# A change to a kernel

A Trainium2 kernel in raw Bass. Each change is traced through the code before it is run; then its result is given, and at the end why.

## The inputs

From the reference program:

~~~python
kernel_name = 'mk_lm_tower_d2_tok_ids1024_r4_63945b'
~~~

The reference program's inputs, by name, type and shape:

~~~text
x: int32 [16, 128]
L0_tok_domain_map: int32 [50257]
L0_tok_emb_table: float32 [50257, 256]
L0_tok_W_exp: float32 [8, 32, 256]
L0_tok_W_proj: float32 [8, 256, 32]
L0_attn_W_dq: float32 [128, 256]
L0_attn_W_uq: float32 [256, 128]
L0_attn_W_dkv: float32 [128, 256]
L0_attn_W_uk: float32 [256, 128]
L0_attn_W_uv: float32 [256, 128]
L0_attn_W_o: float32 [256, 256]
L0_ffn_gate_w: float32 [256, 8]
L0_ffn_gate_b: float32 [8]
L0_ffn_expert_w: float32 [8, 256, 256]
L0_ffn_expert_b: float32 [8, 256]
L1_attn_conv_w: float32 [256, 4]
L1_attn_in_w: float32 [64, 256]
L1_attn_in_b: float32 [64]
L1_attn_dt_w: float32 [16, 256]
L1_attn_dt_b: float32 [16]
L1_attn_tr_w: float32 [64, 16]
L1_attn_out_w: float32 [256, 64]
L1_attn_out_b: float32 [256]
L1_ffn_w_gate: float32 [704, 256]
L1_ffn_w_up: float32 [704, 256]
L1_ffn_w_down: float32 [256, 704]
~~~

## The kernel

This version passes the check below. Parts that the changes do not touch are left out, as marked.

~~~python
import concourse.bass as bass
from concourse import mybir
from contextlib import ExitStack
F32 = mybir.dt.float32
BF16 = mybir.dt.bfloat16
I32 = mybir.dt.int32
ALU = mybir.AluOpType
ACT = mybir.ActivationFunctionType
AX = mybir.AxisListType
SEQS = 16
T = 128
D = 256
KD = D // 128
DOMAINS = 8
EXPAND = 32
LATENT = 128
HEADS = 16
HS = D // HEADS
GROUP = 32
QUARTERS = 4
HPQ = HEADS // QUARTERS
EXPERTS = 8
EPQ = EXPERTS // QUARTERS
STATE = 64
RANK = 16
TAPS = 4
INNER = 704
KI = 6
BLOCK = 16
LN_EPS = 1e-5
THRESHOLD = 0.1
MASKED = -1e30
PAIRS = SEQS // 2
EXPONENT_BITS = 0x7F800000
HALF_BIT = 0x00400000
MAGIC = float(2 ** 22)
GU_TILES = 2 * INNER // 128
FIRST_PIECE = 24
FIRST_COPY = 116
DRIVE_STEPS = 16
TIE_DOWN = 1.0 + 2.0 ** -22
def tower(nc, ids, domain_map, emb_table, w_expand, w_project, w_dq, w_uqT, w_dq_rows, w_dkv,
# ... lines 43 to 45 left out
    with ctx:
        def sb(name, shape, dt=F32):
            return ctx.enter_context(nc.sbuf_tensor(name, shape, dt))
        def sem(name):
            return ctx.enter_context(nc.semaphore(name))
        def sems(name, count):
            return [sem(f"{name}{k}") for k in range(count)]
# ... lines 53 to 58 left out
        ident = sb("ident", [128, 128])
# ... lines 60 to 64 left out
        wexp_sb = sb("wexp_sb", [128, KD, D])
        wproj_sb = sb("wproj_sb", [128, KD, D])
# ... lines 67 to 100 left out
        xT = sb("xT", [128, 2, KD, T])
        e_tok = sb("e_tok", [T, 2, D])
        eT = sb("eT", [128, 2, KD, T])
# ... lines 104 to 108 left out
        v_aug = sb("v_aug", [T, 2, HEADS, HS + 1])
        neg_max = sb("neg_max", [T, 2, HEADS])
        probs = sb("probs", [T, 2, HEADS, T])
        probsT = sb("probsT", [T, 2, HEADS, T])
# ... lines 113 to 115 left out
        n2T = sb("n2T", [128, 2, KD, T])
# ... lines 117 to 145 left out
        psum = ctx.enter_context(nc.psum_tensor("psum", [128, 8, 512], F32))
        pq = psum[:, 0:4, :]
        pback = [psum[:, 4 + u, :] for u in (0, 1)]
        pfront = [psum[:, 6 + u, :] for u in (0, 1)]
# ... lines 150 to 167 left out
        baseT_done, xT_ready = sem("baseT_done"), sem("xT_ready")
        expand_done, masked = sem("expand_done"), sem("masked")
        maskT_done, eT_ready = sem("maskT_done"), sem("eT_ready")
        proj_done, h1_done = sem("proj_done"), sem("h1_done")
# ... lines 172 to 177 left out
        v_done, v_ready = sem("v_done"), sem("v_ready")
        s_done, s_max, p_ready = sems("s_done", 4), sems("s_max", 4), sems("p_ready", 4)
        pt_done, pt_ready = sems("pt_done", 4), sems("pt_ready", 4)
        y_done, y_rsum, y_scaled, h2_done = sem("y_done"), sem("y_rsum"), sem("y_scaled"), sem("h2_done")
        xn2T_done, n2T_ready = sem("xn2T_done"), sem("n2T_ready")
# ... lines 183 to 191 left out
        delta_done, d_stored = sem("delta_done"), sem("d_stored")
# ... lines 193 to 202 left out
        block = ctx.enter_context(nc.Block())
        def head_of(g, j):
            return HPQ * QUARTERS // 2 * (j // 2) + 2 * g + j % 2
        def wait(eng, s, value):
            if isinstance(value, int) and value <= 0:
                return
            eng.wait_ge(s, value)
        def wait_apart(eng, s, value):
            if not isinstance(value, int):
                eng.wait_ge(s, 1)
            eng.wait_ge(s, value)
        def counts(eng, i):
            if isinstance(i, int):
                return 2 * i, [2 * i + 1, 2 * i + 2]
            return eng.snap(2 * i), [eng.snap(2 * i + 1), eng.snap(2 * i + 2)]
        def count(eng, i, u, ahead=0):
            return 2 * i + u + ahead + 1 if isinstance(i, int) else eng.snap(2 * i + (u + ahead + 1))
        def over_steps(eng, step):
            step(0, 0, 4)
            step(0, 1, 4)
            with eng.Fori(1, PAIRS - 2) as i:
                step(i, 0, 4)
                step(i, 1, 4)
            step(PAIRS - 2, 0, 3)
            step(PAIRS - 2, 1, 2)
            step(PAIRS - 1, 0, 1)
            step(PAIRS - 1, 1, 0)
        def flat_of(tensor):
            return tensor[:] if len(tensor.shape) == 2 else tensor[:].rearrange("p k n -> p (k n)")
        def later(eng, n, by):
            return n + by if isinstance(n, int) else eng.snap(n + by)
        def seq(tensor, i, u):
            if isinstance(i, int):
                return tensor[:, 2 * i + u, :]
            return tensor[:, bass.ds(2 * i + u, 1), :].rearrange("p s d -> p (s d)")
        def over_pairs(eng, body):
            body(-1, front=True, back=False)
            body(0, front=True, back=True)
            with eng.Fori(1, PAIRS - 1) as i:
                body(i, front=True, back=True)
            body(PAIRS - 1, front=False, back=True)
# ... lines 244 to 267 left out
        ATTENTION_LOADS = 10
# ... lines 269 to 293 left out
        def _(pool):
            def gather(pair):
                for b in (2 * pair, 2 * pair + 1):
                    for dst, table in ((hidden[:, b, :], emb_table), (dom_i[:, b:b + 1], domain_map)):
                        pool.indirect_dma_start(
                            out=dst, out_offset=None, in_=table,
                            in_offset=bass.IndirectOffsetOnAxis(ap=ids_sb[:, b:b + 1], axis=0)
                        ).then_inc(gathered[min(pair, 2)], 16)
            pool.wait_ge(ids_loaded, 16)
            gather(0)
            pool.memset(ident[:], 1.0).then_inc(pool_set, 1)
            pool.memset(ident_bf[:], 1.0).then_inc(pool_set, 1)
            pool.memset(causal_bf[:], 0.0).then_inc(pool_set, 1)
# ... lines 307 to 315 left out
            pool.affine_select(out=causal_bf[:], in_=causal_bf[:], compare_op=ALU.is_ge, fill=MASKED,
                               base=0, pattern=[[0, HPQ], [-1, 128]], channel_multiplier=1).then_inc(masks_set, 1)
            def rstd_of(k, u, n):
                pool.wait_ge(ln_aggr[k], n)
                pool.tensor_tensor(rstd[:, k, u, :], meanvar[:, k, u, 1:2], ln_eps_col[:],
                                   ALU.add).then_inc(ln_eps[k], 1)
                pool.wait_ge(ln_eps[k], n)
                pool.tensor_tensor(rstd[:, k, u, :], rstd[:, k, u, :], minus_half[:],
                                   ALU.pow).then_inc(ln_rstd[k], 1)
            def body(i, front, back):
# ... lines 326 to 328 left out
                if front:
                    if isinstance(i, int):
                        pool.wait_ge(gathered[i + 1], 64)
                    for u in (0, 1):
                        wait(pool, baseT_done, fbefore)
                        pool.tensor_copy(x_tok[:, u, :], seq(hidden, i + 1, u)).then_inc(base_copied, 1)
                if not back:
# ... lines 336 to 377 left out
            def states(i, u, n):
                wait(pool, outp_done, later(pool, n, -2))
                g, p = ((x[:, :, 2 * i + u] if isinstance(i, int)
                         else x[:, :, bass.ds(2 * i + u, 1)].rearrange("p t s -> p (t s)"))
                        for x in (gated_all, proj_all))
                pool.tensor_tensor(stT[0:STATE, u, :], g, p, ALU.add).then_inc(st_ready, 1)
            def rescale(values, scales, dst, given, n):
                v3, d3 = (x.rearrange("p (b e) -> p b e", e=BLOCK) for x in (values, dst))
                pool.tensor_tensor(d3, v3, scales.unsqueeze(2).to_broadcast(list(v3.shape)),
                                   ALU.mult).then_inc(given, 1)
            def x_rescaled(u, n):
                pool.wait_ge(qx[8], n)
                wait(pool, xqT_done, later(pool, n, -2))
                rescale(xa[:, u, :], xsc[:, u, 1, :], xq[:, u, :], qx[9], n)
            def h_rescaled(u, n):
                pool.wait_ge(qh[8], n)
                wait(pool, hqT_done[1], later(pool, n, -2))
                rescale(hm[:, u, :], hsc[:, u, 1, :], hq[:, u, :], qh[9], n)
            pool.wait_ge(silu_done, T)
# ... lines 397 to 405 left out
            def step(i, u, left):
                if left >= 3:
                    rstd_of(3, 1 - u, count(pool, i, u, 3))
                if left >= 4:
                    states(i + 2, u, count(pool, i, u, 4))
                if left >= 2:
                    x_rescaled(u, count(pool, i, u, 2))
                h_rescaled(u, count(pool, i, u))
            over_steps(pool, step)
        @block.tensor
        def _(pe):
            mm = nc.tensor.matmul
            pe.wait_ge(a_weights, 16 * ATTENTION_LOADS)
            for k in range(KD):
                last = mm(pfront[0][:, 0:LATENT], wuq_sb[:, k, :], wuk_sb[:, k, :],
                          start=(k == 0), stop=(k == KD - 1))
            last.then_inc(prep_pe, 1)
            for k in range(KD):
                last = mm(pback[0][:, 0:D], wuv_sb[:, k, :], woT_sb[:, k, :],
                          start=(k == 0), stop=(k == KD - 1))
            last.then_inc(prep_pe, 1)
            pe.wait_ge(prep_copied, 1)
            mm(pfront[1][:, 0:D], uk_prod[:], wdqr_sb[:], start=True, stop=True).then_inc(prep_pe, 1)
            pe.wait_ge(masks_set, 3)
            def transposes(bank, src, rows=T, chunks=KD):
                for k in range(chunks):
                    last = nc.tensor.transpose(bank[:, k * 128:k * 128 + rows], src[:, k * 128:(k + 1) * 128],
                                               ident[:])
                return last
            def body(i, front, back):
                before, n = counts(pe, i) if back else (None, None)
                fbefore, fn = counts(pe, i + 1) if front else (None, None)
                def scores(u):
                    for g in range(QUARTERS):
                        if u == 0:
                            wait(pe, moe_read[g], before)
                        else:
                            pe.wait_ge(p_ready[g], n[0])
                        if g == 0:
                            pe.wait_ge(q_ready, n[u])
                            pe.wait_ge(k_ready, n[u])
                        for j in range(HPQ):
                            last = mm(pq[:, g, j * T:(j + 1) * T], qT[g * GROUP:(g + 1) * GROUP, u, j // 2, :],
                                      kT[g * GROUP:(g + 1) * GROUP, u, j % 2, j // 2, :], start=(j == 0),
                                      stop=False, skip_group_check=True)
                        last = mm(pq[:, g, :], ident_bf[:], causal_bf[:].rearrange("p h q -> p (h q)"),
                                  start=False, stop=True, skip_group_check=True)
                        last.then_inc(s_done[g], 1)
                def attend(u):
                    def transpose_quarter(g):
                        pe.wait_ge(p_ready[g], n[u])
                        if u == 0:
                            pe.wait_ge(p_ready[g], n[1])
                        else:
                            pe.wait_ge(pt_ready[g], n[0])
                        for j in range(HPQ):
                            last = nc.tensor.transpose(pq[:, g, j * T:(j + 1) * T], probs[:, u, HPQ * g + j, :],
                                                       ident[:])
                        last.then_inc(pt_done[g], 1)
                    def values_quarter(g):
                        pe.wait_ge(pt_ready[g], n[u])
                        if g == 0:
                            pe.wait_ge(v_ready, n[u])
                            wait(pe, d_stored, before)
                        for j in range(HPQ):
                            h = head_of(g, j)
                            last = mm(pback[u][:, h * (HS + 1):(h + 1) * (HS + 1)], probsT[:, u, HPQ * g + j, :],
                                      v_aug[:, u, h, :], start=True, stop=True)
                        return last
                    transpose_quarter(0)
                    transpose_quarter(1)
                    for g in range(QUARTERS):
                        if g + 2 < QUARTERS:
                            transpose_quarter(g + 2)
                        last = values_quarter(g)
                    last.then_inc(y_done, 1)
                def gate_input(u):
                    if isinstance(i, int) and 2 * i + u == 0:
                        pe.wait_ge(a_rest, 16 * (len(a_loads) - ATTENTION_LOADS))
                    pe.wait_ge(ln_norm[1], n[u])
                    transposes(pback[u], n2_tok[:, u, :]).then_inc(xn2T_done, 1)
                def gate(u):
                    pe.wait_ge(n2T_ready, n[u])
                    mm(pback[u][:, 0:EXPERTS], ones_row[:], gateb_sb[:], start=True, stop=False)
                    for k in range(KD):
                        last = mm(pback[u][:, 0:EXPERTS], n2T[:, u, k, :], gatew_sb[:, k, :],
                                  start=False, stop=(k == KD - 1))
                    last.then_inc(gate_done, 1)
                def experts(u, g):
                    if u == 0:
                        pe.wait_ge(pt_ready[g], n[1])
                    else:
                        pe.wait_ge(moe_read[g], n[0])
                    for k in range(KD):
                        last = mm(pq[:, g, :], n2T[:, u, k, :],
                                  expw_sb[:, k, EPQ * g:EPQ * (g + 1), :].rearrange("p e n -> p (e n)"),
                                  start=(k == 0), stop=(k == KD - 1))
                    last.then_inc(moe_done[g], 1)
                def gate_transposed(u):
                    pe.wait_ge(w_ready, n[u])
                    nc.tensor.transpose(pback[u][0:EXPERTS, 0:T], g_w[:, u, :], ident[:]).then_inc(wT_done, 1)
                def expert_bias(u):
                    pe.wait_ge(wT_ready, n[u])
                    mm(pback[u][:, 0:D], wT[:, u, :], expb_sb[:], start=True, stop=True).then_inc(bias_done, 1)
                def recurrence_transposed(u):
                    pe.wait_ge(ln_norm[2], n[u])
                    transposes(pback[u], n3_tok[:, u, :]).then_inc(xn3T_done, 1)
                def recurrence_inputs(u):
                    if isinstance(i, int) and 2 * i + u == 0:
                        pe.wait_ge(dve_set, 6)
                    pe.wait_ge(n3T_ready, n[u])
                    now = [(TAPS - 1, k) for k in range(KD)]
                    steps = [now[0]] + [(j, k) for j in range(TAPS - 1) for k in range(KD)] + [now[1]]
                    for x, (j, k) in enumerate(steps):
                        m = STATE + RANK if j == TAPS - 1 else STATE
                        last = mm(pback[u][0:m, 0:T], intap[:, j, k, 0:m], n3T[:, u, k, j:j + T],
                                  start=(x == 0), stop=(x == len(steps) - 1), skip_group_check=True)
                    last.then_inc(in_done, 1)
                def delta(u):
                    pe.wait_ge(dt_ready, n[u])
                    pe.wait_ge(p_stored, n[u])
                    mm(pback[u][0:STATE, 0:T], trw_sb[STATE:, :], dt_act[STATE:, u, :],
                       start=True, stop=True).then_inc(delta_done, 1)
                def heads(u, ready, w, x, done):
                    pe.wait_ge(ready, fn[u])
                    for c in range(KD):
                        last = mm(pfront[u][:, c * T:(c + 1) * T], w[:, c * 128:(c + 1) * 128], x,
                                  start=True, stop=True)
                    last.then_inc(done, 1)
                def values(u):
                    pe.wait_ge(k_ready, fn[u])
                    mm(pfront[u][:, 0:D], latT[:, u, 1, :], veff_sb[:], start=True, stop=True).then_inc(v_done, 1)
                if front:
                    for u in (0, 1):
                        pe.wait_ge(base_copied, fn[u])
                        wait(pe, v_ready, fbefore)
                        transposes(pfront[u], x_tok[:, u, :]).then_inc(baseT_done, 1)
                if back:
                    scores(0)
                if front:
                    for u in (0, 1):
                        pe.wait_ge(xT_ready, fn[u])
                        for k in range(KD):
                            last = mm(pfront[u][:, 0:D], xT[:, u, k, :], wexp_sb[:, k, :],
                                      start=(k == 0), stop=(k == KD - 1))
                        last.then_inc(expand_done, 1)
                if back:
                    scores(1)
                if front:
                    for u in (0, 1):
                        pe.wait_ge(masked, fn[u])
                        transposes(pfront[u], e_tok[:, u, :]).then_inc(maskT_done, 1)
                if back:
                    attend(0)
                if front:
                    for u in (0, 1):
                        pe.wait_ge(eT_ready, fn[u])
                        for k in range(KD):
                            last = mm(pfront[u][:, 0:D], eT[:, u, k, :], wproj_sb[:, k, :],
                                      start=(k == 0), stop=(k == KD - 1))
                        last.then_inc(proj_done, 1)
                if back:
                    attend(1)
                    gate_input(0)
                if front:
                    for u in (0, 1):
                        pe.wait_ge(ln_norm[0], fn[u])
                        transposes(pfront[u], n_tok[:, u, :]).then_inc(xnT_done, 1)
                if back:
                    gate(0)
                    experts(0, 0)
                    experts(0, 1)
                    experts(0, 2)
                    gate_transposed(0)
                    gate_input(1)
                    experts(0, 3)
                    expert_bias(0)
                    gate(1)
                if front:
                    for u in (0, 1):
                        pe.wait_ge(nT_ready, fn[u])
                        for half_no, w in enumerate((wdq_sb, wdkv_sb)):
                            for k in range(KD):
                                last = mm(pfront[u][:, half_no * T:(half_no + 1) * T], w[:, k, :], nT[:, u, k, :],
                                          start=(k == 0), stop=(k == KD - 1))
                        last.then_inc(lat_done, 1)
                if back:
                    experts(1, 0)
                    experts(1, 1)
                    experts(1, 2)
                    gate_transposed(1)
                    recurrence_transposed(0)
                    experts(1, 3)
                    expert_bias(1)
                    recurrence_inputs(0)
# ... lines 601 to 624 left out
            for m in range(GU_TILES):
                bank = job % QUARTERS
                if job >= QUARTERS:
                    pe.wait_ge(wt_copied, job - QUARTERS + 1)
                for k in range(KD):
                    last = nc.tensor.transpose(pq[:, bank, k * 128:(k + 1) * 128],
                                               wgu_raw[:, m, k * 128:(k + 1) * 128], ident[:])
                last.then_inc(wt_pe, 1)
                job += 1
            pe.wait_ge(w_fp4, 2)
            for k in range(KI):
                bank = job % QUARTERS
                pe.wait_ge(wt_copied, job - QUARTERS + 1)
                rows = min(128, INNER - 128 * k)
                for m in range(KD):
                    last = nc.tensor.transpose(pq[0:rows, bank, m * 128:(m + 1) * 128],
                                               wd_raw[:, m, k * 128:k * 128 + rows], ident[:])
                last.then_inc(wt_pe, 1)
                job += 1
            pe.wait_ge(wt_copied, job)
            def outp(u, n):
                pe.wait_ge(st_ready, n)
                if isinstance(n, int) and n <= 3:
                    wait(pe, h4_done, n - 1)
                else:
                    pe.wait_ge(xqT_ready, later(pe, n, -2))
                mm(poutp, stT[:, u, :], outw_sb[:], start=True, stop=True).then_inc(outp_done, 1)
            def x_transposed(u, n, outputs):
                pe.wait_ge(qx[9], n)
                pe.wait_ge(h4_done, outputs)
                transposes(pxT, xq[:, u, :]).then_inc(xqT_done, 1)
            def gate_up(u, n):
                pe.wait_ge(xqT_ready, n)
                for c in range(3):
                    c0, c1 = c * 512, min((c + 1) * 512, 2 * INNER)
                    for k in range(KD):
                        last = mm(pgu[u][:, c0:c1], xqT[:, u, k, :], wguT[:, k, c0:c1],
                                  start=(k == 0), stop=(k == KD - 1))
                last.then_inc(gu_done, 1)
            def down(u, n, between):
# ... lines 665 to 672 left out
                between()
                wait(pe, res_ready, later(pe, n, -1))
                for k in range(KI):
                    rows = min(128, INNER - 128 * k)
# ... lines 677 to 688 left out
            def step(i, u, left):
                if left >= 1:
                    gate_up(1 - u, count(pe, i, u, 1))
                if left >= 2:
                    x_transposed(u, count(pe, i, u, 2), SEQS if left == 2 else count(pe, i, u, 3))
                down(u, count(pe, i, u), lambda: outp(u, count(pe, i, u, 4)) if left >= 4 else None)
            over_steps(pe, step)
        @block.scalar
        def _(act):
            def copy(dst, src, s, **kw):
                nc.scalar.activation(dst, src, ACT.Copy, **kw).then_inc(s, 1)
            act.wait_ge(prep_pe, 1)
            copy(uk_prod[:], pfront[0][:, 0:LATENT], prep_copied)
            act.wait_ge(prep_pe, 2)
            copy(veff_sb[:], pback[0][:, 0:D], prep_copied)
            act.wait_ge(prep_pe, 3)
            copy(keff_sb[:], pfront[1][:, 0:D], prep_copied)
            act.wait_ge(parity_step, 2)
            def body(i, front, back):
                before, n = counts(act, i) if back else (None, None)
                fbefore, fn = counts(act, i + 1) if front else (None, None)
                def exps(u):
                    for g in range(QUARTERS):
                        act.wait_ge(s_max[g], n[u])
                        if g == 0:
                            wait(act, pt_done[3], before)
                        for j in range(HPQ):
                            h = HPQ * g + j
                            last = nc.scalar.activation(probs[:, u, h, :], pq[:, g, j * T:(j + 1) * T], ACT.Exp,
                                                        bias=neg_max[:, u, h:h + 1])
                        last.then_inc(p_ready[g], 1)
                def probs_out(u, g):
                    act.wait_ge(pt_done[g], n[u])
                    copy(probsT[:, u, HPQ * g:HPQ * (g + 1), :].rearrange("p h q -> p (h q)"),
                         pq[:, g, :], pt_ready[g])
                def gate_input(u):
                    act.wait_ge(xn2T_done, n[u])
                    copy(n2T[:, u].rearrange("p k t -> p (k t)"), pback[u][:, 0:D], n2T_ready)
                def gate(u):
                    act.wait_ge(gate_max, n[u])
                    nc.scalar.activation(g_exp[:, u, :], pback[u][:, 0:EXPERTS], ACT.Exp,
                                         bias=g_small[:, u, 0:1], accum_out=g_small[:, u, 1:2]).then_inc(gate_exp, 1)
                def gate_transposed(u):
                    act.wait_ge(wT_done, n[u])
                    copy(wT[:, u, :], pback[u][0:EXPERTS, 0:T], wT_ready)
                def recurrence_transposed(u):
                    act.wait_ge(xn3T_done, n[u])
                    copy(n3T[:, u, :, TAPS - 1:], pback[u][:, 0:D].rearrange("p (k t) -> p k t", k=KD), n3T_ready)
                def recurrence_inputs(u):
                    act.wait_ge(in_done, n[u])
                    nc.scalar.activation(dt_act[STATE:, u, :], pback[u][STATE:STATE + RANK, 0:T], ACT.Tanh,
                                         bias=dtb_sb[STATE:, :]).then_inc(dt_ready, 1)
                def queries(u):
                    act.wait_ge(q_done, fn[u])
                    copy(qT[:, u].rearrange("p g t -> p (g t)"), pfront[u][:, 0:D], q_ready, scale=HS ** -0.5)
                def keys(u):
                    act.wait_ge(k_done, fn[u])
                    for r in (0, 1):
                        last = nc.scalar.activation(kT[:, u, r].rearrange("p g t -> p (g t)"), pfront[u][:, 0:D],
                                                    ACT.Identity, scale=of_parity[:, r:r + 1])
                    last.then_inc(k_ready, 1)
                if front:
                    for u in (0, 1):
                        act.wait_ge(baseT_done, fn[u])
                        copy(xT[:, u].rearrange("p k t -> p (k t)"), pfront[u][:, 0:D], xT_ready)
                if back:
                    exps(0)
                    exps(1)
                if front:
                    for u in (0, 1):
                        act.wait_ge(maskT_done, fn[u])
                        copy(eT[:, u].rearrange("p k t -> p (k t)"), pfront[u][:, 0:D], eT_ready)
                if back:
                    probs_out(0, 3)
                    for g in range(QUARTERS):
                        probs_out(1, g)
                    gate_input(0)
                if front:
                    for u in (0, 1):
                        act.wait_ge(xnT_done, fn[u])
                        copy(nT[:, u].rearrange("p k t -> p (k t)"), pfront[u][:, 0:D], nT_ready)
                if back:
                    gate(0)
                    gate_transposed(0)
                    gate_input(1)
                    gate(1)
                if front:
                    for u in (0, 1):
                        act.wait_ge(lat_done, fn[u])
                        copy(latT[:, u].rearrange("p k t -> p (k t)"), pfront[u][:, 0:D], lat_ready)
                if back:
                    gate_transposed(1)
                    recurrence_transposed(0)
                    recurrence_inputs(0)
                if front:
                    queries(0)
                    queries(1)
                    keys(0)
                if back:
                    recurrence_transposed(1)
# ... lines 789 to 796 left out
            def x_transposed(u, n):
                act.wait_ge(xqT_done, n)
                copy(xqT[:, u].rearrange("p k t -> p (k t)"), pxT, xqT_ready)
            def silu(u, n):
                act.wait_ge(gu_done, n)
                wait(act, hm_ready, later(act, n, -2))
                nc.scalar.activation(sil[:, u, :], pgu[u][:, 0:INNER], ACT.Silu).then_inc(sil_gate, 1)
            def h_transposed(u, n):
                act.wait_ge(hqT_done[0], n)
                copy(hqT[:, u, 0:4, :].rearrange("p k t -> p (k t)"), pgu[u][:, 0:512], hqT_ready[0])
                act.wait_ge(hqT_done[1], n)
                rows = INNER - 128 * (KI - 1)
                nc.scalar.activation(hqT[:, u, KI - 2, :], pgu[u][:, 512:640], ACT.Copy)
                copy(hqT[0:rows, u, KI - 1, :], pgu[u][0:rows, 640:768], hqT_ready[1])
            x_transposed(0, 1)
            silu(0, 1)
            x_transposed(1, 2)
            def step(i, u, left):
                if left >= 1:
                    silu(1 - u, count(act, i, u, 1))
                if left >= 2:
                    x_transposed(u, count(act, i, u, 2))
                h_transposed(u, count(act, i, u))
            over_steps(act, step)
        @block.vector
        def _(dve):
            V = nc.vector
            def fp4(k, src, tmp, mag, sc, steps, n):
                s3, t3 = (x.rearrange("p (b e) -> p b e", e=BLOCK) for x in (src, tmp))
                def per_block(c):
                    return sc[:, c, :].unsqueeze(2).to_broadcast([s3.shape[0], s3.shape[1], BLOCK])
                if k > 0:
                    dve.wait_ge(steps[k - 1], n)
                if k == 0:
                    V.tensor_reduce(sc[:, 0, :], s3, AX.X, ALU.max, apply_absolute_value=True).then_inc(steps[0], 1)
                elif k == 1:
                    V.tensor_scalar(sc[:, 1, :], sc[:, 0, :], 1.0 / 6.0, 1e-12, ALU.mult,
# ... lines 834 to 847 left out
                elif k == 8:
                    V.tensor_tensor(tmp, tmp, mag, ALU.subtract).then_inc(steps[8], 1)
            V.memset(v_aug[:], 1.0).then_inc(dve_set, 1)
            V.memset(n3T[:], 0.0).then_inc(dve_set, 1)
            V.memset(stT[:], 1.0).then_inc(dve_set, 1)
# ... lines 853 to 861 left out
            def taps():
                dve.wait_ge(a_rest, 16 * (len(a_loads) - ATTENTION_LOADS))
                for j in range(TAPS):
                    for k in range(KD):
                        if j == TAPS - 1:
                            last = V.scalar_tensor_tensor(out=intap[:, j, k, 0:STATE], in0=inw_sb[:, k, :],
                                                          scalar=convw_sb[:, k, j:j + 1], in1=inw_sb[:, k, :],
                                                          op0=ALU.mult, op1=ALU.add)
                        else:
                            last = V.tensor_scalar(intap[:, j, k, 0:STATE], inw_sb[:, k, :],
                                                   convw_sb[:, k, j:j + 1], None, ALU.mult)
                last.then_inc(dve_set, 1)
            def route(part):
                a, b = ((0, 2), (2, 4), (4, SEQS))[part]
                dve.wait_ge(gathered[part], 32 * (b - a))
                if part == 0:
                    dve.wait_ge(pool_set, 5 + DOMAINS)
                V.tensor_copy(dom_f[:, a:b], dom_i[:, a:b]).then_inc(route_step, 1)
                dve.wait_ge(route_step, 2 * part + 1)
                V.tensor_tensor(routed[:, a:b, :], dom_f[:, a:b].unsqueeze(2).to_broadcast([T, b - a, DOMAINS]),
                                dom_no[:].unsqueeze(1).to_broadcast([T, b - a, DOMAINS]),
                                ALU.is_equal).then_inc(route_step, 1)
                dve.wait_ge(route_step, 2 * part + 2)
            def ln_stats_of(k, u, n, x, ready):
                wait_apart(dve, ready, n)
                V.bn_stats(stats[:, k, u, :], x).then_inc(ln_stats[k], 1)
            def ln_aggregate(k, u, n):
                wait_apart(dve, ln_stats[k], n)
                V.bn_aggr(meanvar[:, k, u, :], stats[:, k, u, :]).then_inc(ln_aggr[k], 1)
            def ln_stat(k, u, n, x, ready):
                ln_stats_of(k, u, n, x, ready)
                ln_aggregate(k, u, n)
            def ln_apply(k, u, n, x, dst):
                dve.wait_ge(ln_rstd[k], n)
                V.tensor_scalar(dst, x, meanvar[:, k, u, 0:1], rstd[:, k, u, :], ALU.subtract,
                                ALU.mult).then_inc(ln_norm[k], 1)
            def weight_scales():
                dve.wait_ge(b_weights, 16 * len(b_loads))
                raws = ((wgu_raw, wgu_sc), (wd_raw, wd_sc))
                for raw, sc in raws:
                    V.tensor_reduce(sc[:, 0, :], raw[:].rearrange("p k (b e) -> p (k b) e", e=BLOCK), AX.X,
                                    ALU.max, apply_absolute_value=True).then_inc(w_scales, 1)
                dve.wait_ge(w_scales, 2)
                for raw, sc in raws:
# ... lines 906 to 912 left out
            def body(i, front, back):
                before, n = counts(dve, i) if back else (None, None)
                fbefore, fn = counts(dve, i + 1) if front else (None, None)
                def maxima(u):
                    for g in range(QUARTERS):
                        dve.wait_ge(s_done[g], n[u])
                        V.tensor_reduce(neg_max[:, u, HPQ * g:HPQ * (g + 1)],
                                        pq[:, g, :].rearrange("p (h k) -> p h k", h=HPQ), AX.X, ALU.max,
                                        negate=True).then_inc(s_max[g], 1)
                def probs_out(u, g):
                    dve.wait_ge(pt_done[g], n[u])
                    V.tensor_copy(probsT[:, u, HPQ * g:HPQ * (g + 1), :].rearrange("p h q -> p (h q)"),
                                  pq[:, g, :]).then_inc(pt_ready[g], 1)
                def attention_out(u):
                    yv = pback[u][:, 0:HEADS * (HS + 1)].rearrange("p (h d) -> p h d", h=HEADS)
                    dve.wait_ge(y_done, n[u])
                    V.reciprocal(rsum[:, u, :], yv[:, :, HS]).then_inc(y_rsum, 1)
                    dve.wait_ge(y_rsum, n[u])
                    V.tensor_tensor(y_tok[:, u, :].rearrange("p (h d) -> p h d", h=HEADS), yv[:, :, 0:HS],
                                    rsum[:, u, :].unsqueeze(2).to_broadcast([T, HEADS, HS]),
                                    ALU.mult).then_inc(y_scaled, 1)
                    dve.wait_ge(y_scaled, n[u])
                    V.tensor_tensor(seq(hidden, i, u), seq(hidden, i, u), y_tok[:, u, :], ALU.add).then_inc(h2_done, 1)
                    ln_stat(1, u, n[u], seq(hidden, i, u), h2_done)
                def gate(u):
                    dve.wait_ge(gate_done, n[u])
                    V.tensor_reduce(g_small[:, u, 0:1], pback[u][:, 0:EXPERTS], AX.X, ALU.max,
                                    negate=True).then_inc(gate_max, 1)
                def gate_weights(u):
                    dve.wait_ge(gate_exp, n[u])
# ... lines 943 to 959 left out
                def mix(u):
                    chains = (acc, acc2)
                    dve.wait_ge(w_ready, n[u])
                    for g in range(QUARTERS):
                        dve.wait_ge(moe_done[g], n[u])
                        if g:
                            dve.wait_ge(moe_read[g - 1], n[u])
                        for x in range(EPQ):
                            a, e = chains[x], EPQ * g + x
                            p = pq[:, g, x * D:(x + 1) * D]
                            if g == 0:
                                last = V.tensor_scalar(a[:, u, :], p, g_w[:, u, e:e + 1], None, ALU.mult)
                            else:
                                last = V.scalar_tensor_tensor(out=a[:, u, :], in0=p, scalar=g_w[:, u, e:e + 1],
                                                              in1=a[:, u, :], op0=ALU.mult, op1=ALU.add)
                        last.then_inc(moe_read[g], 1)
                    dve.wait_ge(moe_read[QUARTERS - 1], n[u])
                    V.tensor_tensor(acc[:, u, :], acc[:, u, :], acc2[:, u, :], ALU.add).then_inc(mix_step[0], 1)
                    dve.wait_ge(bias_done, n[u])
                    dve.wait_ge(mix_step[0], n[u])
                    V.tensor_tensor(acc[:, u, :], pback[u][:, 0:D], acc[:, u, :], ALU.add).then_inc(mix_step[1], 1)
                    dve.wait_ge(mix_step[1], n[u])
                    V.tensor_tensor(seq(hidden, i, u), seq(hidden, i, u), acc[:, u, :], ALU.add).then_inc(h3_done, 1)
                    ln_stat(2, u, n[u], seq(hidden, i, u), h3_done)
                def step_major(tensor, u):
                    if isinstance(i, int):
                        return tensor[:, 0:T, 2 * i + u]
                    return tensor[:, 0:T, bass.ds(2 * i + u, 1)].rearrange("p t s -> p (t s)")
                def projected(u):
                    dve.wait_ge(in_done, n[u])
                    V.tensor_scalar(step_major(proj_all, u), pback[u][0:STATE, 0:T], inb_sb[:], None,
                                    ALU.add).then_inc(p_stored, 1)
                def deltas(u):
                    dve.wait_ge(delta_done, n[u])
                    V.tensor_scalar(step_major(delta_all, u), pback[u][0:STATE, 0:T], 1.0, None, ALU.mult).then_inc(d_stored, 1)
                def values(u):
                    dve.wait_ge(v_done, fn[u])
                    V.tensor_copy(v_aug[:, u, :, 0:HS],
                                  pfront[u][:, 0:D].rearrange("p (h d) -> p h d", h=HEADS)).then_inc(v_ready, 1)
                if front and isinstance(i, int) and i < 1:
                    route(i + 1)
                if back:
                    maxima(0)
                if front:
                    for u in (0, 1):
                        dve.wait_ge(expand_done, fn[u])
                        V.tensor_tensor(e_tok[:, u, :].rearrange("p (n e) -> p n e", n=DOMAINS),
                                        pfront[u][:, 0:D].rearrange("p (n e) -> p n e", n=DOMAINS),
                                        seq(routed, i + 1, u).unsqueeze(2).to_broadcast([T, DOMAINS, EXPAND]),
                                        ALU.mult).then_inc(masked, 1)
                if back:
                    maxima(1)
                    for g in range(3):
                        probs_out(0, g)
                    attention_out(0)
                if front:
                    for u in (0, 1):
                        dve.wait_ge(proj_done, fn[u])
                        V.scalar_tensor_tensor(out=seq(hidden, i + 1, u), in0=pfront[u][:, 0:D], scalar=0.1,
                                               in1=seq(hidden, i + 1, u), op0=ALU.mult, op1=ALU.add).then_inc(h1_done, 1)
                        ln_stat(0, u, fn[u], seq(hidden, i + 1, u), h1_done)
                if back:
                    ln_apply(1, 0, n[0], seq(hidden, i, 0), n2_tok[:, 0, :])
                if front:
                    for u in (0, 1):
                        ln_apply(0, u, fn[u], seq(hidden, i + 1, u), n_tok[:, u, :])
                if back:
                    attention_out(1)
                    gate(0)
                    gate_weights(0)
                    ln_apply(1, 1, n[1], seq(hidden, i, 1), n2_tok[:, 1, :])
                    mix(0)
                    gate(1)
                    gate_weights(1)
                    ln_apply(2, 0, n[0], seq(hidden, i, 0), n3_tok[:, 0, :])
                    mix(1)
                    projected(0)
                    ln_apply(2, 1, n[1], seq(hidden, i, 1), n3_tok[:, 1, :])
# ... lines 1038 to 1051 left out
            over_pairs(dve, body)
            dve.wait_ge(d_stored, SEQS)
            dve.wait_ge(p_stored, SEQS)
            V.tensor_copy(u_now[:], delta_all[:, 0, :]).then_inc(u_ready, 1)
            def drive_piece(p):
                a, b = p * DRIVE_STEPS, (p + 1) * DRIVE_STEPS
                V.tensor_tensor(drive[:, a:b, :], proj_all[:, a:b, :], delta_all[:, a + 1:b + 1, :],
                                ALU.add).then_inc(drive_ready, 1)
            def weight_copy(job):
                bank = job % QUARTERS
                dve.wait_ge(wt_pe, job + 1)
                if job < GU_TILES:
                    V.tensor_copy(wguT[:, :, job * 128:(job + 1) * 128],
                                  pq[:, bank, 0:D].rearrange("p (k n) -> p k n", k=KD)).then_inc(wt_copied, 1)
                else:
                    k = job - GU_TILES
                    rows = min(128, INNER - 128 * k)
                    V.tensor_copy(wdT[0:rows, k, :], pq[0:rows, bank, 0:D]).then_inc(wt_copied, 1)
            drive_piece(0)
            pieces = [(wgu_tmp[:, m, :], wgu_mag[:, m, :]) for m in range(GU_TILES)]
            pieces += [(x, y) for x, y in ((wd_tmp[:, c:min(c + D, KD * INNER)], wd_mag[:, c:min(c + D, KD * INNER)])
                                           for c in range(0, KD * INNER, D))]
            for t in range(T):
# ... lines 1075 to 1083 left out
                if 0 <= part < len(pieces):
                    tmp, mag = pieces[part]
                    if not odd:
                        dve.wait_ge(w_scaled, 1 if part < GU_TILES else 2)
                        V.tensor_scalar(mag.bitcast(I32), tmp.bitcast(I32), EXPONENT_BITS, HALF_BIT,
                                        ALU.bitwise_and, ALU.bitwise_or).then_inc(w_bits, 1)
                    else:
                        dve.wait_ge(w_bits, part + 1)
                        V.tensor_scalar(mag, mag, 1.5, MAGIC, ALU.max, ALU.mult).then_inc(w_magic, 1)
            for job in range(GU_TILES, GU_TILES + KI):
                weight_copy(job)
            def add_outp(i, u, n):
                dve.wait_ge(outp_done, n)
                V.tensor_tensor(seq(hidden, i, u), poutp, seq(hidden, i, u), ALU.add).then_inc(h4_done, 1)
            def x_norm(i, u, n):
                wait(dve, qx[9], later(dve, n, -2))
                ln_apply(3, u, n, seq(hidden, i, u), xa[:, u, :])
            def x_fp4(k, u, n):
                if k == 0:
                    dve.wait_ge(ln_norm[3], n)
                fp4(k, xa[:, u, :], xa[:, u, :], xmag[:, u, :], xsc[:, u], qx, n)
            def h_product(u, n):
                dve.wait_ge(sil_gate, n)
                wait(dve, qh[9], later(dve, n, -2))
                V.tensor_tensor(hm[:, u, :], sil[:, u, :], pgu[u][:, INNER:2 * INNER],
                                ALU.mult).then_inc(hm_ready, 1)
            def h_fp4(k, u, n):
                if k == 0:
                    dve.wait_ge(hm_ready, n)
                fp4(k, hm[:, u, :], hm[:, u, :], hmag[:, u, :], hsc[:, u], qh, n)
            def result(i, u, n, stores_before):
                dve.wait_ge(down_done, n)
                wait(dve, stored[u], stores_before)
                V.tensor_tensor(res[:, u, :], pdown, seq(hidden, i, u), ALU.add).then_inc(res_ready, 1)
            def x_stats(i, u, n):
                add_outp(i, u, n)
                ln_stats_of(3, u, n, seq(hidden, i, u), h4_done)
                ln_aggregate(3, u, n)
# ... lines 1122 to 1157 left out
def kernel(**inputs):
# ... lines 1159 to 1195 left out
    for name, a in laid.items():
        a = np.ascontiguousarray(a)
        arrays[f"in_{name}"] = a
        args.append(nc.dram_tensor(f"in_{name}", a.shape, mybir.dt.from_np(a.dtype), kind="ExternalInput").ap())
    args.append(nc.dram_tensor("result", (SEQS, T, D), F32, kind="ExternalOutput").ap())
# ... lines 1201 to 1204 left out
~~~

## The check

Each version is built for the chip and then run in the instruction-level simulator with its race detector on. The run must end, and the outputs must be finite and agree with the reference within bounds. A version can fail by a data race, a semaphore race, a deadlock, NaN or inf, wrong values, a read of memory that it has not written, or a refusal by the build. The simulator fills memory that was never written with NaN and refuses most reads of bytes that still belong to an earlier tile.

## Change 1, to the kernel above

~~~diff
--- before.py
+++ after.py
@@ -451,34 +451,27 @@
                         last = mm(pq[:, g, :], ident_bf[:], causal_bf[:].rearrange("p h q -> p (h q)"),
                                   start=False, stop=True, skip_group_check=True)
                         last.then_inc(s_done[g], 1)
-                def attend(u):
-                    def transpose_quarter(g):
-                        pe.wait_ge(p_ready[g], n[u])
-                        if u == 0:
-                            pe.wait_ge(p_ready[g], n[1])
-                        else:
-                            pe.wait_ge(pt_ready[g], n[0])
-                        for j in range(HPQ):
-                            last = nc.tensor.transpose(pq[:, g, j * T:(j + 1) * T], probs[:, u, HPQ * g + j, :],
-                                                       ident[:])
-                        last.then_inc(pt_done[g], 1)
-                    def values_quarter(g):
-                        pe.wait_ge(pt_ready[g], n[u])
-                        if g == 0:
-                            pe.wait_ge(v_ready, n[u])
-                            wait(pe, d_stored, before)
-                        for j in range(HPQ):
-                            h = head_of(g, j)
-                            last = mm(pback[u][:, h * (HS + 1):(h + 1) * (HS + 1)], probsT[:, u, HPQ * g + j, :],
-                                      v_aug[:, u, h, :], start=True, stop=True)
-                        return last
-                    transpose_quarter(0)
-                    transpose_quarter(1)
-                    for g in range(QUARTERS):
-                        if g + 2 < QUARTERS:
-                            transpose_quarter(g + 2)
-                        last = values_quarter(g)
-                    last.then_inc(y_done, 1)
+                def probs_transposed(u, g):
+                    pe.wait_ge(p_ready[g], n[u])
+                    if u == 0:
+                        pe.wait_ge(p_ready[g], n[1])
+                    else:
+                        pe.wait_ge(pt_ready[g], n[0])
+                    for j in range(HPQ):
+                        last = nc.tensor.transpose(pq[:, g, j * T:(j + 1) * T], probs[:, u, HPQ * g + j, :],
+                                                   ident[:])
+                    last.then_inc(pt_done[g], 1)
+                def attend(u, g):
+                    pe.wait_ge(pt_ready[g], n[u])
+                    if g == 0:
+                        pe.wait_ge(v_ready, n[u])
+                        wait(pe, d_stored, before)
+                    for j in range(HPQ):
+                        h = head_of(g, j)
+                        last = mm(pback[u][:, h * (HS + 1):(h + 1) * (HS + 1)], probsT[:, u, HPQ * g + j, :],
+                                  v_aug[:, u, h, :], start=True, stop=True)
+                    if g == QUARTERS - 1:
+                        last.then_inc(y_done, 1)
                 def gate_input(u):
                     if isinstance(i, int) and 2 * i + u == 0:
                         pe.wait_ge(a_rest, 16 * (len(a_loads) - ATTENTION_LOADS))
@@ -540,40 +533,66 @@
                         pe.wait_ge(base_copied, fn[u])
                         wait(pe, v_ready, fbefore)
                         transposes(pfront[u], x_tok[:, u, :]).then_inc(baseT_done, 1)
+                def expand(u):
+                    pe.wait_ge(xT_ready, fn[u])
+                    for k in range(KD):
+                        last = mm(pfront[u][:, 0:D], xT[:, u, k, :], wexp_sb[:, k, :],
+                                  start=(k == 0), stop=(k == KD - 1))
+                    last.then_inc(expand_done, 1)
+                def masked_transposed(u):
+                    pe.wait_ge(masked, fn[u])
+                    transposes(pfront[u], e_tok[:, u, :]).then_inc(maskT_done, 1)
+                def project(u):
+                    pe.wait_ge(eT_ready, fn[u])
+                    for k in range(KD):
+                        last = mm(pfront[u][:, 0:D], eT[:, u, k, :], wproj_sb[:, k, :],
+                                  start=(k == 0), stop=(k == KD - 1))
+                    last.then_inc(proj_done, 1)
                 if back:
                     scores(0)
-                if front:
-                    for u in (0, 1):
-                        pe.wait_ge(xT_ready, fn[u])
-                        for k in range(KD):
-                            last = mm(pfront[u][:, 0:D], xT[:, u, k, :], wexp_sb[:, k, :],
-                                      start=(k == 0), stop=(k == KD - 1))
-                        last.then_inc(expand_done, 1)
-                if back:
                     scores(1)
-                if front:
-                    for u in (0, 1):
-                        pe.wait_ge(masked, fn[u])
-                        transposes(pfront[u], e_tok[:, u, :]).then_inc(maskT_done, 1)
-                if back:
-                    attend(0)
-                if front:
-                    for u in (0, 1):
-                        pe.wait_ge(eT_ready, fn[u])
-                        for k in range(KD):
-                            last = mm(pfront[u][:, 0:D], eT[:, u, k, :], wproj_sb[:, k, :],
-                                      start=(k == 0), stop=(k == KD - 1))
-                        last.then_inc(proj_done, 1)
-                if back:
-                    attend(1)
+                    probs_transposed(0, 0)
+                    probs_transposed(0, 1)
+                    probs_transposed(0, 2)
+                if front:
+                    expand(0)
+                if back:
+                    probs_transposed(0, 3)
+                    attend(0, 0)
+                    probs_transposed(1, 0)
+                if front:
+                    expand(1)
+                if back:
+                    attend(0, 1)
+                    probs_transposed(1, 1)
+                if front:
+                    masked_transposed(0)
+                if back:
+                    attend(0, 2)
+                    probs_transposed(1, 2)
+                if front:
+                    masked_transposed(1)
+                if back:
+                    attend(0, 3)
+                    probs_transposed(1, 3)
+                if front:
+                    project(0)
+                if back:
+                    attend(1, 0)
+                    attend(1, 1)
+                if front:
+                    project(1)
+                if back:
+                    attend(1, 2)
+                    attend(1, 3)
                     gate_input(0)
+                    experts(0, 0)
                 if front:
                     for u in (0, 1):
                         pe.wait_ge(ln_norm[0], fn[u])
                         transposes(pfront[u], n_tok[:, u, :]).then_inc(xnT_done, 1)
                 if back:
                     gate(0)
-                    experts(0, 0)
                     experts(0, 1)
                     experts(0, 2)
                     gate_transposed(0)
@@ -754,14 +773,21 @@
                 if back:
                     exps(0)
                     exps(1)
-                if front:
-                    for u in (0, 1):
-                        act.wait_ge(maskT_done, fn[u])
-                        copy(eT[:, u].rearrange("p k t -> p (k t)"), pfront[u][:, 0:D], eT_ready)
+                def masked_transposed(u):
+                    act.wait_ge(maskT_done, fn[u])
+                    copy(eT[:, u].rearrange("p k t -> p (k t)"), pfront[u][:, 0:D], eT_ready)
                 if back:
                     probs_out(0, 3)
-                    for g in range(QUARTERS):
-                        probs_out(1, g)
+                    probs_out(1, 0)
+                    probs_out(1, 1)
+                if front:
+                    masked_transposed(0)
+                if back:
+                    probs_out(1, 2)
+                if front:
+                    masked_transposed(1)
+                if back:
+                    probs_out(1, 3)
                     gate_input(0)
                 if front:
                     for u in (0, 1):
@@ -1000,6 +1026,10 @@
                     route(i + 1)
                 if back:
                     maxima(0)
+                if back:
+                    maxima(1)
+                    for g in range(3):
+                        probs_out(0, g)
                 if front:
                     for u in (0, 1):
                         dve.wait_ge(expand_done, fn[u])
@@ -1008,9 +1038,6 @@
                                         seq(routed, i + 1, u).unsqueeze(2).to_broadcast([T, DOMAINS, EXPAND]),
                                         ALU.mult).then_inc(masked, 1)
                 if back:
-                    maxima(1)
-                    for g in range(3):
-                        probs_out(0, g)
                     attention_out(0)
                 if front:
                     for u in (0, 1):
~~~

### Trace

1. Hunks in order.
   - PE: `attend(u)` is split into `probs_transposed(u, g)` (`probs` to `pq` bank g, `pt_done[g]`) and `attend(u, g)` (`probsT`, `v_aug` to `pback[u]`, with `y_done` only at g = 3).
   - PE schedule: `expand`, `masked_transposed` and `project` (on `pfront[u]`) become functions, interleaved with the quarters. `scores(1)` moves ahead of the expansion.
   - PE: `experts(0, 0)` moves from after `gate(0)` to just after `gate_input(0)`. It touches `n2T`, `expw_sb`, `pq` bank 0 and `moe_done[0]`.
   - ACT: the two `eT` copies are interleaved with `probs_out(1, g)`.
   - DVE: `maxima(1)` and `probs_out(0, 0..2)` move ahead of the masking of `e_tok`.

2. Are the waits of the split attention kept? `probs_transposed` keeps `pe.wait_ge(p_ready[g], n[u])`, then `p_ready[g], n[1]` for u = 0 or `pt_ready[g], n[0]` for u = 1. `attend(u, 0)` keeps `pt_ready[0]`, `v_ready` and `d_stored`, and every g keeps its own `pt_ready[g]`. For pair 0, n = [1, 2]. Bank 1 is transposed for u = 0 after `p_ready[1]` is 2, so both exps have read that bank. It is transposed for u = 1 after `pt_ready[1]` is 1, so the first evacuation has finished. All waits survive the split.

3. Does `y_done` count right? `if g == QUARTERS - 1:` increments once per u, giving 1 after `attend(0, 3)` and 2 after `attend(1, 3)` in pair 0. `attention_out(u)` waits for n[u] = 1, 2. In pair 3, n = [7, 8], and in pair 7, n = [15, 16]. The Trainium skill states that matmuls start and complete in program order, so the last matmul's increment covers earlier quarters.

4. Does the new interleaving form a cycle? Pair 0 with front, fn = [3, 4].
   - PE `scores(1)` needs `p_ready[g]` = 1, from ACT `exps(0)`, which needs `s_max[g]` = 1 from DVE `maxima(0)`. None of these depends on the expansion.
   - `probs_transposed(0, 0..2)` needs `p_ready` = 2, from `exps(1)` after `maxima(1)`. DVE now does `maxima(1)` before waiting for `expand_done`, and this is required because PE's `expand(0)` comes after these transposes.
   - DVE `probs_out(0, 0..2)` needs `pt_done[0..2]` = 1, all issued before `expand(0)`. DVE then waits for `expand_done` 3 and 4.
   - PE reaches `expand(1)` after `attend(0, 0)` and `probs_transposed(1, 0)`, which need `pt_ready[0]` = 1, already produced by DVE. `v_ready` came from the earlier body.
   - PE `probs_transposed(0, 3)` precedes ACT's `probs_out(0, 3)`, which feeds `attend(0, 3)`.
   - PE `masked_transposed(0)` needs `masked` = 3. DVE gives this without waiting on later PE work.
   - ACT waits `maskT_done` 3 after `probs_out(1, 1)`, whose PE transpose precedes `masked_transposed(0)`. `probs_out(1, 2)` likewise precedes `masked_transposed(1)`.
   - PE `project(0)` waits `eT_ready` = 3, and ACT supplies it. `project(1)` needs 4, which follows `probs_out(1, 2)`.
   - `gate_input(0)` needs `ln_norm[1]`, which DVE issues after both `proj_done` waits. Both projections are already queued earlier on PE.

   No cycle appears in the printed lines. The pool's part of the layer norm order is left out.

5. Does a `pfront` or `eT`, `e_tok` access lose its order? `expand(u)` waits `xT_ready`, so ACT has read the bank. DVE reads it after `expand_done`. `masked_transposed` waits `masked`, and `project` waits `eT_ready`. DVE reads the projection after `proj_done`. The chain per u is the former one. `e_tok` is rewritten only after `expand_done` of the next pair, which follows the prior transposes in PE program order.

6. At the ends: `body(-1)` has front only, so it runs `expand(0)`, `expand(1)`, `masked_transposed`, `project` in order against DVE's masking and ACT's `eT` copies; u = 0 then 1 agrees everywhere. `body(7)` has back only, and the quarters chain as in step 4 without the front waits.

7. Now the moved `experts(0, 0)`. Its waits for u = 0 are `pe.wait_ge(pt_ready[g], n[1])`, i.e. `pt_ready[0]` = 2 in pair 0. That protects `pq` bank 0, which ACT `probs_out(1, 0)` has finished reading. Its operand is `n2T[:, u, k, :]`, with u = 0. Who writes that? ACT's `gate_input(0)`: `act.wait_ge(xn2T_done, n[u])`, then `copy(n2T[:, u]..., pback[u][:, 0:D], n2T_ready)`.

8. Is PE's read ordered after that copy? Formerly `gate(0)` stood ahead with `pe.wait_ge(n2T_ready, n[u])`, covering all later `experts(0, *)`. Now the PE sequence is `attend(1, 3)`, `gate_input(0)`, `experts(0, 0)`, the front `n_tok` transposes, `gate(0)`. PE `gate_input(0)` waits `ln_norm[1]` and increments `xn2T_done`; that releases ACT but does not hold PE. `pt_ready[0]` = 2 is raised by ACT's `probs_out(1, 0)`, several instructions before the `n2T` copy. The waits `eT_ready` and `pt_ready[3]` = 2 in `project` and `attend(1, 3)` are also before it. No earlier wait by PE implies `n2T_ready` = 1.

9. Can another path close it? The copy cannot start before `xn2T_done` = 1, incremented by the transpose immediately preceding the expert matmuls. PE needs only its already met `pt_ready[0]` wait before reading. So the two accesses to `n2T[:, 0]` are unordered, and the read would ordinarily come first. In pair 0 `n2T` holds no result yet (a memset could be in left-out lines, which would not order the copy). In pair 3 the wait is `pt_ready[0]` = 8 while the needed count is `n2T_ready` = 7, and PE would use the values of pair 2. In pair 7 the same gap stands with 16 against 15.

10. Other experts: `experts(0, 1..3)` still follow `gate(0)`, and `experts(1, *)` follow `gate(1)`. `moe_done[0]` being earlier is harmless to DVE, whose `mix(0)` waits `w_ready` first.

11. Weighing: the schedule changes of attention and front work hold. The moved `experts(0, 0)` has lost the only wait on `n2T_ready`, so ACT's write and PE's read of `n2T[:, 0]` are unordered in every pair. NaN from unwritten bytes or stale values would be consequences of the same fault, but the detector should name the unordered pair first. The forecast is a data race on `n2T`.

Verdict before the run: it fails with a data race (chance of passing: 3 in 100).

### Result

The version failed with a data race.

~~~text
RaceCondition: Single-core race (core 0)
WRITE(n2T) without proper synchronization with prior op READ(n2T) which is PE instruction #166, but this WRITE is only synchronized with PE instructions through #165.
Prior Instruction I-740 :  PE Matmult wait:S[pt_ready0]>=2 out=[dt.float32@psum_set:[[4096, 128], [1, 512]]] in=[dt.float32@expw_sb_set:[[4096, 128], [1, 512]], dt.float32@n2T_set:[[512, 128], [1, 128]]] start_tensor_calc=True stop_tensor_calc=False tile_size=(128, 128) tile_position=(0, 0) 
Current Instruction I-1768 : ACT Activation wait:S[xn2T_done]>=1 out=[dt.float32@n2T_set:[[512, 128], [1, 256]]] in=[dt.float32@psum_set+2048:[[4096, 128], [1, 256]], 0, 1, 0] func=ActivationFunctionType.Copy  update:S[n2T_ready]++1
~~~

## Trying a fix

Step 8 found it. The prior READ is PE #166, I-740, the first matmul of `experts(0, 0)`, behind `pt_ready0` >= 2; the unsynchronized WRITE is ACT's I-1768, whose `xn2T_done` >= 1 reaches only PE #165. The experts need their own `n2T_ready` wait, which keeps their new place.

~~~diff
--- before.py
+++ after.py
@@ -486,4 +486,6 @@
                     last.then_inc(gate_done, 1)
                 def experts(u, g):
+                    if g == 0:
+                        pe.wait_ge(n2T_ready, n[u])
                     if u == 0:
                         pe.wait_ge(pt_ready[g], n[1])
~~~

PE now reads `n2T` only after ACT's copy. That copy needs `xn2T_done`, raised just before by `gate_input(0)`, and ACT makes it before waiting for `xnT_done`, so no cycle arises. For u = 1, `gate(1)` has already waited for the same count. Later experts follow in PE order, and the next pair's copy follows their reads. The remaining risk is a second fault hidden in the rearranged attention, where the recounted waits show none. Chance of passing: 90 in 100.

The patched version passed the check.

The pass confirms that the added wait orders PE's reads of `n2T` after ACT's copy and closes no cycle; the patched version was not run on a chip. This cures the fault and keeps the new position of `experts(0, 0)`. Where a body has both front and back work, its `n_tok` transposes now stand behind this wait too. For u = 1 the wait repeats that of `gate(1)` and adds no order.

## Why change 1 failed

A consumer's read must be ordered after the write of a producer on another engine, by its own wait, by an earlier wait on its engine, or through a chain of other waits and increments; none of these held for the moved `experts(0, 0)`. Before the change, `pe.wait_ge(n2T_ready, n[u])` in `gate(0)` stood ahead of all the `experts(0, g)` calls. A chip would be harmed too: the Trainium skill's architecture overview says engines run in parallel and synchronise only through semaphores, so PE can read old or partly written `n2T`. No chip run is shown.

The trace in hindsight. The forecast before the run was right, and by the real cause: steps 7 to 9 decided it, and they hold. The patched version settles step 4's doubt for this check: the interleaved quarters, expansion and projection end without deadlock, although the Pool's part of the layer norm order was left out. The pass also agrees with the orders claimed in steps 2, 5 and 6, though no run tested those hunks alone. Step 9's remark on a memset in left-out lines was a guess that the finding did not need. The failing run stopped in pair 0, so the stale values forecast for pairs 3 and 7 were not seen.

To carry over. When a block is moved ahead of a neighbour on the same engine, list the waits that the neighbour performed for it; here a wait for a free PSUM bank did not stand in for the wait on the copied operand.
